# A change to a kernel

A Trainium2 kernel in raw Bass. Each change is traced through the code before it is run; then its result is given, and at the end why.

## The inputs

The reference program's inputs, by name, type and shape:

~~~text
x: float32 [3125, 64]
src: int32 [100000]
dst: int32 [100000]
edge_attr_32: float32 [100000, 32]
L1_gnn_We: float32 [32, 64]
L1_gnn_be: float32 [64]
L1_gnn_W1: float32 [64, 64]
L1_gnn_b1: float32 [64]
L1_gnn_gamma: float32 [64]
L1_gnn_beta: float32 [64]
L1_gnn_W2: float32 [64, 64]
L1_gnn_b2: float32 [64]
L2_gnn_W: float32 [64, 64]
L2_gnn_b: float32 [64]
L2_gnn_Wr: float32 [64, 64]
L2_gnn_br: float32 [64]
L3_gnn_W: float32 [64, 256]
L3_gnn_att_src: float32 [1, 4, 64]
L3_gnn_att_dst: float32 [1, 4, 64]
L3_gnn_bias: float32 [64]
~~~

## The kernel

This version passes the check below. Parts that the changes do not touch are left out, as marked.

~~~python
from contextlib import ExitStack
import concourse.bass as bass
from concourse import mybir
ALU = mybir.AluOpType
ACT = mybir.ActivationFunctionType
AX = mybir.AxisListType.X
F32 = mybir.dt.float32
F16 = mybir.dt.float16
BF16 = mybir.dt.bfloat16
I32 = mybir.dt.int32
P = 128
LO = 2048.0
# ... lines 13 to 15 left out
    def add(self, ins):
        ins.then_inc(self.sem, 1)
        self.n += 1
        return ins
    def here(self):
        self.eng.wait_ge(self.sem, self.base + self.n)
# ... lines 22 to 26 left out
def gnn_kernel(nc, x, dst, edges, We, be, W1, b1, gamma, beta, W2, b2, Wl, bl, Wr, br, Wg, att_s, att_d, bias_g, out):
    N, D = out.shape
# ... lines 29 to 43 left out
    H = att_s.shape[1]
# ... lines 45 to 50 left out
    XS = 256.0
    S1 = D + 1
# ... lines 53 to 59 left out
    NG = 5
    NT = T // NG
# ... lines 62 to 65 left out
    SEED = float(0x5F3759DF)
# ... lines 67 to 84 left out
    with ExitStack() as ctx:
# ... lines 86 to 160 left out
        F = sb("F", [P, T, 4 * S1], F16)
        FN = sb("FN", [P, T, 2 * S1], F16)
# ... lines 163 to 165 left out
        r1 = sb("r1", [P, NG, 2 * S1], F32)
# ... lines 167 to 173 left out
        rd = sb("rd", [P, NG], F32)
# ... lines 175 to 178 left out
        acc = xs
# ... lines 180 to 270 left out
        s_v3 = sem("s_v3")
# ... lines 272 to 310 left out
        def pairs_of(t0):
            return F[:, t0:t0 + NT, :].rearrange("p t (e l c) -> p (t e) l c", e=2, l=2)
        def unit(h, b, t):
            return (h * NG + b) * T + t
        TURN = {}
        for h_ in range(H):
            for b_ in range(NG):
                for j_ in range(NT):
                    TURN[h_, b_, j_] = (h_ * NG + b_) * NT + j_
        def before(h, b, j):
            mine = TURN[h, b, j]
            same = [n_ for (h_, b_, j_), n_ in TURN.items() if BANKS[b_][j_] == BANKS[b][j] and n_ < mine]
# ... lines 323 to 400 left out
        s_F = sem("s_F")
        s_post = sem("s_post")
        s_nad = sem("s_nad")
        s_M = sem("s_M")
        s_Mu = sem("s_Mu")
# ... lines 406 to 408 left out
        s_ring = sem("s_ring")
# ... lines 410 to 424 left out
        s_fhi = sem("s_fhi")
# ... lines 426 to 443 left out
        def _(sp):
# ... lines 445 to 465 left out
            for o_, i_ in ((w2[0:D, :], W2),
                           (w2[D:S1, :], b2[None, :]), (wlr[:, 0:D], Wl), (wlr[:, D:2 * D], Wr), (wg[0:D], Wg.rearrange("k (h d) -> k h d", h=H)),
                           (wg[D:P], Wg.rearrange("k (h d) -> k h d", h=H)),
                           (biases[:, 0], bl[None, :].to_broadcast([P, D])), (biases[:, 1], br[None, :].to_broadcast([P, D])),
                           (biases[:, 2], bias_g[None, :].to_broadcast([P, D]))):
# ... lines 471 to 479 left out
            for e, a_ in enumerate((att_s, att_d)):
                sp.dma_start(att[:, e], a_.to_broadcast([P, H, D])).then_inc(s_att, 16)
# ... lines 482 to 518 left out
            with sp.Else():
                sp.wait_ge(s_rowsout, 16)
                for blk in range(1, H * NG):
                    if blk >= 2:
                        sp.wait_ge(s_M, (blk - 1) * T)
                    else:
                        sp.wait_ge(s_whl, 1)
                    b_ = blk % NG
                    sp.dma_start(nadS[blk % 2], minus_dram[blk // NG:blk // NG + 1, b_ * NG * P:(b_ + 1) * NG * P].to_broadcast([P, NG * P])).then_inc(s_nadl[blk % 2], 16)
            for b in range(NG):
                t0 = b * NT
                sp.wait_ge(s_fin, b + 1)
                if b == NG - 1:
                    sp.dma_start(out[t0 * P:(t0 + FRONT) * P, :].rearrange("(t p) d -> p t d", p=P), acc[:, t0:t0 + FRONT, :]).then_inc(s_out, 16)
                    sp.wait_ge(s_end, 1)
                    sp.dma_start(out[(t0 + FRONT) * P:(T - 1) * P, :].rearrange("(t p) d -> p t d", p=P), acc[:, t0 + FRONT:T - 1, :]).then_inc(s_out, 16)
                    sp.wait_ge(s_end, 2)
                    sp.dma_start(out[(T - 1) * P:N, :], acc[0:LAST, T - 1, :]).then_inc(s_out, 16)
                else:
                    sp.dma_start(out[t0 * P:(t0 + NT) * P, :].rearrange("(t p) d -> p t d", p=P), acc[:, t0:t0 + NT, :]).then_inc(s_out, 16)
            sp.wait_ge(s_out, 16 * (NG + 2))
        @block.gpsimd
        def _(pool):
# ... lines 542 to 561 left out
            def side(kk, b):
# ... lines 563 to 565 left out
                pool.tensor_tensor(xc[:, b % 2, 0:n, :], xs[:, t0:t0 + n, :], nrm[:, 3, t0:t0 + n, None].to_broadcast([P, n, D]), ALU.mult).then_inc(s_xc, 1)
# ... lines 567 to 598 left out
            for b, (t0, n) in enumerate(BL):
# ... lines 600 to 606 left out
                pool.tensor_tensor(xc[:, b % 2, 0:n, :], xs[:, t0:t0 + n, :], biases[:, 0:1, :].to_broadcast([P, n, D]), ALU.add).then_inc(s_g, 1)
                pool.wait_ge(s_g, b + 2)
                pool.tensor_tensor(xc[:, b % 2, 0:n, :], xc[:, b % 2, 0:n, :], biases[:, 1:2, :].to_broadcast([P, n, D]), ALU.add).then_inc(s_xc, 1)
# ... lines 610 to 632 left out
        def _(act):
# ... lines 634 to 647 left out
            def positions(i, k):
                par = k % 2
                act.wait_ge(s_ki, i * 2 + (k + 1))
                act.activation(pl2[:, par], ki[:, 1, :, :, None].to_broadcast([P, WG, K, 2]), ACT.Copy).then_inc(s_pl, 1)
# ... lines 652 to 655 left out
            def low_attrs(i, k, u):
                w0, w1_ = HALVES[u]
                act.wait_ge(s_dif, i * 4 + (k * 2 + u + 1))
                act.activation(eahl[:, w0 * K:w1_ * K, DE:2 * DE], attrs(k % 2, w0, w1_), ACT.Copy, scale=LO).then_inc(s_lo, 1)
# ... lines 660 to 692 left out
            act.activation(w1[D:P, :], w1[D:P, :], ACT.Copy, scale=1.0 / LO).then_inc(s_wes, 1)
            act.activation(weS[DE:2 * DE, :], weS[DE:2 * DE, :], ACT.Copy, scale=1.0 / LO).then_inc(s_wes, 1)
# ... lines 695 to 701 left out
            def low(kk, b, extra=0):
                t0, n = BL[b]
                act.wait_ge(s_agg, kk * NB + (b + 1))
                if isinstance(kk, int) and kk >= 10:
                    if b >= 2 and kk == 12:
                        act.wait_ge(s_o, b - 1)
                    elif kk == 11 and b < 2:
# ... lines 709 to 713 left out
                act.activation(plo[:, b % 2, 0:n, :], bank[:, b, 0:n * 2 * D].rearrange("p (t c) -> p t c", c=2 * D)[:, :, D:2 * D], ACT.Copy, scale=1.0 / LO).then_inc(s_plo, 1)
# ... lines 715 to 747 left out
                act.activation(eaT[0:D, t0 * P:(t0 + n) * P], eaT[0:D, t0 * P:(t0 + n) * P], ACT.Relu, bias=bnv[:, 5:6], scale=bnv[:, 4:5]).then_inc(s_relu, 1)
            def root2(b):
                n = BL[b][1]
                act.wait_ge(s_var, NB + b + 1)
                act.activation(dev2(b)[:, 0:n], mv2(b)[:, 0:n, 1], ACT.Sqrt, bias=eps_c[:]).then_inc(s_sd, 1)
            def applied(b):
                t0, n = BL[b]
                act.wait_ge(s_rs, b + 1)
                for j in range(n):
                    last = act.activation(xs[:, t0 + j, :], sum2(b)[:, j, :], ACT.Identity, bias=shift2(b)[:, j:j + 1], scale=inv2(b)[:, j:j + 1])
                last.then_inc(s_ap, 1)
            for b in range(3):
                relu(b)
            root2(0)
            for b in range(NB):
                if b + 3 < NB:
                    relu(b + 3)
                if b + 1 < NB:
                    root2(b + 1)
                applied(b)
            for b in range(NB):
                low(11, b)
            def l2_take(b):
                n = BL[b][1]
                act.wait_ge(s_m7, b + 1)
                act.activation(zT[:, b % 2, 0:n * P], bank[:, 7, 0:n * P], ACT.Copy).then_inc(s_oT, 1)
            def high_x(b):
                t0, n = BL[b]
                act.wait_ge(s_x3, b + 1)
                act.activation(V[:, b % 2, 0:n, :], xs[:, t0:t0 + n, :], ACT.Copy, scale=LO).then_inc(s_xh, 1)
                act.activation(GH[:, 1, t0:t0 + n, 0:D], xs[:, t0:t0 + n, :], ACT.Copy).then_inc(s_xh, 1)
            def turned(b):
                t0, n = BL[b]
                act.wait_ge(s_xt, b + 1)
                act.activation(xT[:, t0 * P:(t0 + n) * P], bank[:, b, 0:n * P], ACT.Copy).then_inc(s_xT, 1)
            def high_f(h, g):
                gi = h * NG + g
                t0 = g * NT
                act.wait_ge(s_vx, gi + 1)
                if h:
                    act.wait_ge(s_Mu, unit(h - 1, NG - 1, t0 + NT - 1) + 1)
                act.activation(pairs_of(t0)[:, :, 0, :], Vx[gi % 2].rearrange("p t e c -> p (t e) c"), ACT.Copy, scale=1.0 / LO).then_inc(s_fhi, 1)
            def copy_nad():
                act.wait_ge(s_nad, 1)
                act.activation(nadS[0], pnad0, ACT.Copy).then_inc(s_nads, 1)
            for b in range(NB + 4):
                if b < NB:
                    low(12, b)
                if 1 <= b <= NB:
                    l2_take(b - 1)
                if 2 <= b < NB + 2:
                    root(2 * NB + b - 2, BL[b - 2][1])
                if 3 <= b < NB + 3:
                    high_x(b - 3)
                if b >= 4:
                    turned(b - 4)
                if b == 8:
                    copy_nad()
            act.activation(small[0:1, 61:62], onesP[0:1, :], ACT.Exp)
            act.wait_ge(s_arg, 1)
            act.activation(ex[:], ex[:], ACT.Exp, scale=1.0 / XS).then_inc(s_exp, 1)
            act.activation(small[0:1, 62:63], onesP[0:1, :], ACT.Sigmoid)
            high_f(0, 0)
            act.wait_ge(s_flag3, 1)
            dense3 = act.value_load(flag[0:1, 1:2], min_val=0, max_val=1)
            with act.If(dense3 == 1):
                def take(h, b):
                    act.wait_ge(s_Mu, unit(h, b, T - 1) + 1)
                    act.wait_ge(s_post, h * NG + b)
                    for j in range(NT):
                        t = b * NT + j
                        act.activation(r1[:, j], bank[:, BANKS[b][j], 0:2 * S1], ACT.Identity, scale=ex[:, 1, h, t:t + 1]).then_inc(s_c2, 1)
                for h in range(H):
                    for b in range(NG):
                        blk = h * NG + b
                        if blk:
                            act.wait_ge(s_nadl[blk % 2], 16 * ((blk + 1) // 2))
                        else:
                            act.wait_ge(s_nads, 1)
                        for t in range(T):
# ... lines 828 to 837 stand in the diff
                                if mi >= RB:
                                    act.wait_ge(s_Mu, mi - RB + 1)
                                    if unit_of(mi - RB) in APART:
                                        act.wait_ge(s_N, APART[unit_of(mi - RB)] + 1)
                                act.activation(Mr[:, mi % RB, :], nadS[blk % 2], ACT.Sigmoid, bias=steep[:, h, t:t + 1], scale=-STEEP / XS).then_inc(s_step, 1)
                act.activation(small[0:1, 63:64], onesP[0:1, :], ACT.Sqrt)
                act.wait_ge(s_post, H * NG - 1)
                for j in range(NT):
                    t = (NG - 1) * NT + j
                    act.wait_ge(s_Mu, unit(H - 1, NG - 1, T - LATE) + j + 1)
                    act.activation(r1[:, j], bank[:, BANKS[NG - 1][j], 0:2 * S1], ACT.Identity, scale=ex[:, 1, H - 1, t:t + 1]).then_inc(s_c2, 1)
                for part_, (a_, z_) in enumerate(((0, FRONT), (FRONT, NT))):
                    act.wait_ge(s_var, 3 * NB + part_ + 1)
                    act.activation(sd[:, a_:z_], mv[:, a_:z_, 1], ACT.Sqrt, bias=eps_c[:]).then_inc(s_sd, 1)
                act.wait_ge(s_rs, NB + 1)
                for j in range(FRONT):
                    t = (NG - 1) * NT + j
                    last = act.activation(acc[:, t, :], acc[:, t, :], ACT.Identity, bias=small[:, 40 + j:41 + j], scale=small[:, 32 + j:33 + j])
                last.then_inc(s_fin, 1)
            with act.Else():
                act.wait_ge(g_wa, 1)
                act.activation(g_ws[:, 2], g_ws[:, 1], ACT.Exp).then_inc(g_we, 1)
                with act.Fori(0, H) as h:
                    with act.Fori(0, GC) as ch:
                        act.wait_ge(g_wa, h * GC + (ch + 2))
                        act.activation(g_w[0:GE, 3 * H:4 * H], g_w[0:GE, 2 * H:3 * H], ACT.Exp).then_inc(g_we, 1)
                for b in range(NG):
                    root(3 * NB + b, NT)
        @block.vector
        def _(v):
            c = Count(v, s_v)
            c.add(v.memset(bound[:, 0:1], 0.0))
            c.add(v.memset(dsts[0:1, 0:ROW].bitcast(F32), 0.0))
            c.add(v.memset(jump[:, :, ROW:ROW + 1], float(ROW)))
            for k in range(8):
                c.here()
                c.add(v.tensor_scalar(bound[:, 2 ** k:2 ** (k + 1)], bound[:, 0:2 ** k], float(W * 2 ** k), None, ALU.add))
            c.here()
            v.sem_inc(s_bound, 1)
            v.wait_ge(s_wlo, 1)
            c.add(v.tensor_copy(wlo[:], bank[:, 2, 0:2]))
            c.here()
            v.tensor_scalar(ident, bound[:, 0:P], wlo[:, 0:1], None, ALU.is_equal).then_inc(s_ident, 1)
            v.wait_ge(s_first, 64)
            own_rows = dsts[:].rearrange("p (r c) -> p r c", c=ROW)
            c.add(v.tensor_copy(firsts[:], own_rows[:, 1:, 0]))
            v.tensor_tensor(jump[:, :, 0:ROW], own_rows[:, 1:], own_rows[:, 0:RC], ALU.subtract).then_inc(s_jump, 1)
            c.here()
            for k in range(RC):
                v.tensor_scalar(less[:, k], bound[0:RP], firsts[:, k:k + 1], None, ALU.is_gt).then_inc(s_less, 1)
            for b in range(2):
                v.wait_ge(s_rows, b + 1)
                v.tensor_copy(cnt[:, b:b + 1], bank[:, 6 + b, ROW:ROW + 1]).then_inc(s_cnt, 1)
                c.add(v.tensor_scalar(found[:], bank[:, 6 + b, 0:ROW], wlo[:, b:b + 1], None, ALU.is_lt, ALU.add, accum_out=cnt[:, 2 + b:3 + b]))
                c.here()
                v.sem_inc(s_cnt, 1)
                v.wait_ge(s_start, b + 1)
                v.tensor_scalar(starts_row[:, b * P:(b + 1) * P], bank[0:1, b, 0:P], -float(ROW), 0.0, ALU.add, ALU.max).then_inc(s_startrow, 1)
            v.wait_ge(s_iota, 7)
            def pairs(ap, n):
                return ap.rearrange("p (n e) -> p n e", e=2)[:, None, :, :].to_broadcast([P, n, ap.shape[1] // 2, 2])
            def along(one_hots, ramp, values):
                n = ramp.shape[1]
                v_ = values.rearrange("p w k -> p (w k)").rearrange("p (m e) -> p m e", e=2)[:, None, :, :].to_broadcast([P, n, NC // 2, 2])
                return v.tensor_tensor(one_hots.rearrange("p n (m e) -> p n m e", e=2), ramp[:, :, None, :].to_broadcast([P, n, NC // 2, 2]), v_, ALU.is_equal)
            def keys(i, k, step):
                par = k % 2
                edge = raw[:, par]
                c.here()
                if step == 0:
                    v.wait_ge(s_raw[par], i * (16 * WG) + 16 * WG * (k // 2 + 1))
                    if k:
                        v.wait_ge(s_pl, i * 2 + k)
                        v.wait_ge(s_ohj, i * 2 + k)
                    v.tensor_scalar(ki[:, 0], edge[:, :, :, 0], 7, None, ALU.arith_shift_right).then_inc(s_kt, 1)
                    c.add(v.tensor_tensor(dl16[:], edge[:, :, :, 1], woff[:], ALU.subtract))
                    v.tensor_scalar(ki[:, 1], edge[:, :, :, 0], 127, None, ALU.bitwise_and).then_inc(s_ki, 1)
                else:
                    v.wait_ge(s_kt, i * 2 + (k + 1))
                    c.add(v.scalar_tensor_tensor(key2[:, par], dl16[:, :, :, None].to_broadcast([P, WG, K, 2]), float(T), ki[:, 0, :, :, None].to_broadcast([P, WG, K, 2]), ALU.mult, ALU.add))
                    c.add(v.tensor_scalar(woff[:], woff[:], float(W * WG), None, ALU.add))
# ... lines 919 to 925 left out
            def build_unit(i, par, u):
# ... lines 927 to 930 left out
                for k in range(K):
                    half = WIDE[k] // 2
                    v.tensor_tensor(ohk[:, o:o + n, OK[k]:OK[k + 1]].rearrange("p w (n e) -> p w n e", e=2), pairs(iota_key[:, OK[k]:OK[k + 1]], n),
                                    key2[:, par, w0:w1_, k, None, :].to_broadcast([P, n, half, 2]), ALU.is_equal)
                v.tensor_tensor(ohp[:, o:o + n].rearrange("p w k (n e) -> p (w k) n e", e=2), pairs(iota_p[:], n * K),
                                pl2[:, par, w0:w1_].rearrange("p w k e -> p (w k) e")[:, :, None, :].to_broadcast([P, n * K, P // 2, 2]), ALU.is_equal).then_inc(s_oh, 1)
            def build_group(i, par, more):
                v.wait_ge(s_pl, i * 2 + (par + 1))
                c.here()
                for u in range(NU):
# ... lines 941 to 943 left out
                    elif more and u == 2:
# ... lines 945 to 947 left out
            for step in range(2):
                keys(0, 0, step)
# ... lines 950 to 958 left out
            def norms():
                c.add(v.reciprocal(nrm[:, 4:6, :], nrm[:, 0:2, :]))
                c.here()
                c.add(v.tensor_scalar(nrm[:, 7, :], nrm[:, 4, :], LO, None, ALU.mult))
            def more_norms():
# ... lines 964 to 966 left out
                c.add(v.tensor_scalar(nrm[:, 9, :], nd, LO, None, ALU.mult))
                c.here()
                c.add(v.tensor_scalar(nrm[:, 2, :], nrm[:, 6, :], 0.9 * LO, None, ALU.mult))
                c.add(v.tensor_tensor(nrm[:, 10, :], nrm[:, 9, :], nd, ALU.mult))
                c.add(v.tensor_scalar(nrm[:, 3, :], ns, 0.1 * LO, None, ALU.mult))
                c.here()
            def cols(row, t0, n):
                return nrm[:, row, t0:t0 + n, None].to_broadcast([P, n, D])
            def split(src, par, t0, n, shows=True):
                c.here()
                c.add(v.tensor_scalar(GH[:, par, t0:t0 + n, 0:D], src, 1.0 / LO, None, ALU.mult))
                c.here()
                last = v.scalar_tensor_tensor(GH[:, par, t0:t0 + n, D:2 * D], GH[:, par, t0:t0 + n, 0:D], -LO, src, ALU.mult, ALU.add)
# ... lines 980 to 983 left out
            def first(shows):
                for b, (t0, n) in enumerate(BL):
                    if not shows:
                        c.here()
                    elif b >= 2:
# ... lines 989 to 1009 left out
            c.add(v.tensor_scalar(chk1[:, 0:1], bank[0:1, 7, 256:257], float(E), None, ALU.is_equal))
            c.add(v.tensor_scalar(chk1[:, 1:2], bank[0:1, 7, 257:258], 0.0, None, ALU.is_equal))
            c.add(v.tensor_scalar(chk1[:, 3:4], bank[0:1, 7, 258:259], float(E), None, ALU.is_equal))
# ... lines 1013 to 1028 left out
            with v.If(dense == 0):
                v.wait_ge(g_cst, 5)
                with v.Fori(0, GC) as ch:
# ... lines 1032 to 1040 left out
                    v.tensor_scalar(g_ea[0:GE, DE:2 * DE], g_tmp[0:GE, :], LO, None, ALU.mult).then_inc(g_vA, 1)
# ... lines 1042 to 1096 left out
            def weights(step):
                if step == 0:
# ... lines 1099 to 1103 left out
                    c.add(v.memset(part[D:P, 0:1], 1.0 / LO))
# ... lines 1105 to 1111 left out
                elif step == 1:
                    c.add(v.tensor_scalar(w32[:, 0:H * D], wg.rearrange("p h d -> p (h d)"), XS, None, ALU.mult))
                    c.add(v.tensor_scalar(w32[:, H * D:GS + H], wa.rearrange("p e h -> p (e h)"), XS, None, ALU.mult))
# ... lines 1115 to 1121 left out
                elif step == 2:
                    c.here()
                    v.tensor_scalar(nad_w[:], whl[:, :, GS:GS + 1].to_broadcast([P, 2, P]), -1.0, None, ALU.mult).then_inc(s_whl, 1)
# ... lines 1125 to 1139 left out
            def norm(m, y, n, o):
# ... lines 1141 to 1151 left out
                c.add(v.reciprocal(small[:, 32:32 + n], sd[:, 0:n]))
# ... lines 1153 to 1158 left out
            for b, (t0, n) in enumerate(BL):
# ... lines 1160 to 1166 left out
                c.add(v.tensor_scalar(V[:, b % 2, 0:n, :], xb, LO, None, ALU.mult))
# ... lines 1168 to 1177 left out
            c.add(v.reciprocal(bnv[:, 3:4], bnv[:, 2:3]))
# ... lines 1179 to 1199 left out
            def l1_scales(b):
# ... lines 1201 to 1203 left out
                c.add(v.reciprocal(inv2(b)[:, 0:n], dev2(b)[:, 0:n]))
# ... lines 1205 to 1223 left out
                c.add(v.tensor_tensor(V[:, b % 2, 0:n, :], s_, cols(10, t0, n), ALU.mult))
                split(V[:, b % 2, 0:n, :], 0, t0, n)
            general_hop(12)
            def low_x(b):
                t0, n = BL[b]
                v.wait_ge(s_xh, 2 * b + 2)
                v.scalar_tensor_tensor(GH[:, 1, t0:t0 + n, D:2 * D], GH[:, 1, t0:t0 + n, 0:D], -LO, V[:, b % 2, 0:n, :], ALU.mult, ALU.add).then_inc(s_xl, 1)
            v.wait_ge(s_cst, 3)
            v.memset(own16, XS ** 0.5).then_inc(s_own, 1)
            for b in range(NB + 3):
                if b < NB:
                    t0, n = BL[b]
                    s_ = sums(12, b, False)
                    if b >= 2:
                        v.wait_ge(s_m7, b - 1)
                    v.tensor_tensor(z[:, b % 2, 0:n, 0:D], s_, cols(5, t0, n), ALU.mult).then_inc(s_o, 1)
                    own = bass.AP(C[:].tensor, C[:].offset + t0 * (TP + P), [list(C[:].ap[0]), [TP + P, n], [1, P]])
                    v.tensor_tensor(own, own, ident16[:, None, :].to_broadcast([P, n, P]), ALU.add).then_inc(s_self, 1)
                if 2 <= b < NB + 2:
                    t0, n = BL[b - 2]
                    v.wait_ge(s_y, NB + b - 1)
                    v.wait_ge(s_xc, 9 * NB + b - 1)
                    if b >= 4:
                        v.wait_ge(s_xl, b - 3)
                    v.tensor_tensor(V[:, b % 2, 0:n, :], bank[:, b - 2, 0:n * D].rearrange("p (t d) -> p t d", d=D), xc[:, b % 2, 0:n, :], ALU.add).then_inc(s_xcu, 1)
                    v.wait_ge(s_xcu, 9 * NB + b - 1 + 2)
                    norm(2 * NB + b - 2, V[:, b % 2, 0:n, :], n, xs[:, t0:t0 + n, :]).then_inc(s_x3, 1)
                if b >= 3:
                    low_x(b - 3)
            v.wait_ge(s_asad, 1)
            c.add(v.tensor_copy(asad[:].rearrange("p e h t -> p (e h) t"), pas.rearrange("p (t e) -> p e t", e=2 * H)))
            c.here()
            c.add(v.tensor_reduce(amax[:, 0, 0:H], asad[:, 0], AX, ALU.max))
            c.add(v.tensor_reduce(amax[:, 0, H:2 * H], asad[:, 0], AX, ALU.min))
            c.add(v.tensor_scalar(minus_d[:], asad[:, 1], -1.0, None, ALU.mult))
            c.here()
            v.tensor_scalar(amax[:, 0, H:2 * H], amax[:, 0, H:2 * H], -1.0, None, ALU.mult).then_inc(s_am, 1)
            c.add(v.tensor_scalar(steep[:], asad[:, 0], STEEP / XS, None, ALU.mult))
            v.wait_ge(s_A, 1)
            Ab = amax[:, 1, 0:H, None].to_broadcast([P, H, T])
            c.add(v.tensor_tensor(ex[:, 0], asad[:, 0], Ab, ALU.subtract))
            c.add(v.tensor_tensor(ex[:, 1], asad[:, 1], Ab, ALU.add))
            c.add(v.tensor_tensor(chk1[:, 0:H], amax[0:1, 1, 0:H], amax[0:1, 1, H:2 * H], ALU.add))
            c.here()
            c.add(v.tensor_scalar(ex[:, 2:4], ex[:, 0:2], 0.2, None, ALU.mult))
            c.add(v.tensor_reduce(chk1[:, 4:5], chk1[:, 0:H], AX, ALU.max))
            c.here()
            c.add(v.tensor_tensor(mx, ex[:, 1], ex[:, 3], ALU.max))
            c.add(v.tensor_scalar(chk1[:, 6:7], chk1[:, 4:5], WIDEST * XS, None, ALU.is_le))
            c.here()
            gd = ex[:].rearrange("p (a b) h t -> p a b (h t)", b=2)[:, :, 1]
            v.tensor_tensor(gd, gd, mx.rearrange("p h t -> p (h t)")[:, None, :].to_broadcast([P, 2, H * T]), ALU.subtract).then_inc(s_arg, 1)
            c.add(v.tensor_scalar(chk1[:, 7:8], wmax[:], 900.0, None, ALU.is_le))
            c.here()
            c.add(v.tensor_tensor(chk1[:, 5:6], chk1[:, 6:7], chk1[:, 7:8], ALU.mult))
            c.here()
            c.add(v.tensor_tensor(chk1[:, 4:5], chk1[:, 5:6], flag[:, 0:1], ALU.mult))
            c.here()
            v.tensor_copy(flag[:, 1:2], chk1[:, 4:5]).then_inc(s_flag3, 1)
            v.wait_ge(s_exp, 1)
            c.add(v.tensor_scalar(E2[:, 0], E2[:, 0], LO, None, ALU.mult))
            c.add(v.tensor_scalar(E2[:, 1], E2[:, 1], -LO, None, ALU.mult))
            c.here()
            def scaled(h, g):
                gi = h * NG + g
                t0 = g * NT
                v.wait_ge(s_xw, gi + 1)
                if gi >= 2:
                    v.wait_ge(s_F, gi - 1)
                v.tensor_tensor(Vx[gi % 2], pxw[:, :, None, :].to_broadcast([P, NT, 2, S1]),
                                E2[:, :, h, t0:t0 + NT].rearrange("p e t -> p t e")[:, :, :, None].to_broadcast([P, NT, 2, S1]), ALU.mult).then_inc(s_vx, 1)
            scaled(0, 0)
            v.wait_ge(s_nad, 2)
            v.tensor_copy(minus_row[:], bank[0:H * T, 1, 0:P]).then_inc(s_minusrow, 1)
            v.wait_ge(s_flag3, 1)
            dense3 = v.value_load(flag[0:1, 1:2], min_val=0, max_val=1)
            main, c = c, Count(v, s_v3)
            with v.If(dense3 == 1):
                def low_f(h, g):
                    gi = h * NG + g
# ... lines 1304 to 1328 stand in the diff
                        v.wait_ge(s_post, (H - 1) * NG + b + 1)
                        for j in range(NT):
                            c.add(v.bn_stats(small[:, 6 * j:6 * j + 6], acc[:, t0 + j, :]))
                    elif step == 1:
                        c.here()
                        for j in range(NT):
                            c.add(v.bn_aggr(mv[:, j, :], small[:, 6 * j:6 * j + 6]))
                        c.here()
                        c.add(v.tensor_scalar(nw[:, 0], mv[:, :, 1], EPS, None, ALU.add))
                        c.here()
                        c.add(v.tensor_scalar(nw[:, 1].bitcast(I32), nw[:, 0].bitcast(I32), 1, None, ALU.arith_shift_right))
                        c.here()
                        c.add(v.tensor_scalar(nw[:, 2].bitcast(I32), nw[:, 1].bitcast(I32), -1.0, SEED, ALU.mult, ALU.add))
                    elif step < 5:
                        c.here()
                        c.add(v.tensor_tensor(nw[:, 3], nw[:, 2], nw[:, 2], ALU.mult))
                        c.here()
                        c.add(v.scalar_tensor_tensor(nw[:, 1], nw[:, 3], -0.5, nw[:, 0], ALU.mult, ALU.mult))
                        c.here()
                        c.add(v.scalar_tensor_tensor(nw[:, 2], nw[:, 1], 1.5, nw[:, 2], ALU.add, ALU.mult))
                    else:
                        c.here()
                        for j in range(NT):
                            last = v.tensor_scalar(acc[:, t0 + j, :], acc[:, t0 + j, :], mv[:, j, 0:1], nw[:, 2, j:j + 1], ALU.subtract, ALU.mult)
                            if j < NT - 1:
                                c.add(last)
                        last.then_inc(s_fin, 1)
                def complement(h, b, t):
                    ni = APART[h, b, t]
                    v.wait_ge(s_M, unit(h, b, t) + 1)
                    if ni >= RN:
# ... lines 1360 to 1365 stand in the diff
                    for b in range(NG):
                        blk = h * NG + b
                        for t in range(T):
# ... lines 1369 to 1386 stand in the diff
                                if t == 14:
# ... lines 1388 to 1397 stand in the diff
                            else:
                                if blk:
                                    v.wait_ge(s_nadl[blk % 2], 16 * ((blk + 1) // 2))
                                else:
                                    v.wait_ge(s_nads, 1)
                                if mi >= RB:
                                    v.wait_ge(s_Mu, mi - RB + 1)
                                    if unit_of(mi - RB) in APART:
                                        v.wait_ge(s_N, APART[unit_of(mi - RB)] + 1)
                                v.scalar_tensor_tensor(Mr[:, mi % RB, :], nadS[blk % 2], asad[:, 0, h, t:t + 1], C[:, t, b * NT * P:(b + 1) * NT * P], ALU.is_lt, ALU.mult).then_inc(s_M, 1)
                            if t and apart(h, b, t - 1):
                                complement(h, b, t - 1)
                def tile_in(j):
                    t = (NG - 1) * NT + j
                    v.wait_ge(s_c2, TURN[H - 1, NG - 1, j] + 1)
                    v.scalar_tensor_tensor(r1[:, j], bank[:, BANKS[NG - 1][j], 2 * S1:4 * S1], ex[:, 3, H - 1, t:t + 1], r1[:, j], ALU.mult, ALU.add).then_inc(s_ring, 1)
                def joined(a_, z_):
                    v.wait_ge(s_ring, TURN[H - 1, NG - 1, z_ - 1] + 1)
                    c.add(v.scalar_tensor_tensor(q[:, a_:z_], r1[:, a_:z_, S1:2 * S1], 1.0 / LO, r1[:, a_:z_, 0:S1], ALU.mult, ALU.add))
                    c.here()
                    c.add(v.tensor_scalar(rd[:, a_:z_], q[:, a_:z_, D], 1e-16 * XS, float(H), ALU.add, ALU.mult))
                def shares(a_, z_):
                    c.here()
                    c.add(v.reciprocal(rd[:, a_:z_], rd[:, a_:z_]))
                def added(a_, z_):
                    c.here()
                    for j in range(a_, z_):
                        t = (NG - 1) * NT + j
                        c.add(v.scalar_tensor_tensor(acc[:, t, :], q[:, j, 0:D], rd[:, j:j + 1], acc[:, t, :], ALU.mult, ALU.add))
                def moments(a_, z_):
                    c.here()
                    for j in range(a_, z_):
                        c.add(v.bn_stats(small[:, 6 * j:6 * j + 6], acc[:, (NG - 1) * NT + j, :]))
                    c.here()
                    for j in range(a_, z_):
                        last = v.bn_aggr(mv[:, j, :], small[:, 6 * j:6 * j + 6])
                        if j < z_ - 1:
                            c.add(last)
                    last.then_inc(s_var, 1)
                def inverse(a_, z_, m):
                    v.wait_ge(s_var, m)
                    v.wait_ge(s_sd, m)
                    c.add(v.reciprocal(small[:, 32 + a_:32 + z_], sd[:, a_:z_]))
                    c.here()
                for j in range(FRONT):
                    tile_in(j)
                joined(0, FRONT)
                tile_in(FRONT)
                shares(0, FRONT)
                added(0, FRONT)
                for j in range(FRONT + 1, NT):
                    tile_in(j)
                moments(0, FRONT)
                joined(FRONT, NT)
                shares(FRONT, NT)
                inverse(0, FRONT, 3 * NB + 1)
                v.scalar_tensor_tensor(small[:, 40:40 + FRONT], mv[:, 0:FRONT, 0], -1.0, small[:, 32:32 + FRONT], ALU.mult, ALU.mult).then_inc(s_rs, 1)
                added(FRONT, NT)
                moments(FRONT, NT)
                inverse(FRONT, NT, 3 * NB + 2)
                for j in range(FRONT, NT):
                    t = (NG - 1) * NT + j
                    v.tensor_scalar(acc[:, t, :], acc[:, t, :], mv[:, j, 0:1], small[:, 32 + j:33 + j], ALU.subtract, ALU.mult).then_inc(s_end, 1)
            with v.Else():
                v.wait_ge(g_cst3, 5)
                v.wait_ge(s_nads, 1)
                v.wait_ge(s_fhi, 1)
                x_ = Count(v, g_vX)
                for t in range(T):
                    v.wait_ge(g_xt, t + 1)
                    v.tensor_copy(eaT[0:D, t * P:(t + 1) * P], bank[0:D, 2 + t % 2, 0:P]).then_inc(g_xtc, 1)
                    v.wait_ge(g_xw, t + 1)
                    x_.add(v.tensor_copy(asad[:].rearrange("p e h t -> p (e h) t")[:, :, t], bank[:, t % 2, H * D:GS + H]))
                    v.tensor_copy(g_tabs[:, t, 0:H * D], bank[:, t % 2, 0:H * D]).then_inc(g_xwt, 1)
                x_.here()
                x_.add(v.tensor_copy(g_nm, asad[:, 0].rearrange("p h t -> p t h")))
                x_.add(v.tensor_copy(g_tabd[:, :, H:2 * H], asad[:, 1].rearrange("p h t -> p t h")))
                v.wait_ge(g_xwt, T)
                v.tensor_copy(g_tabs[:, :, H * D:GS], asad[:, 0].rearrange("p h t -> p t h")).then_inc(g_tabs_r, 1)
                x_.here()
                with v.Fori(0, GC) as ch:
# ... lines 1479 to 1485 left out
                    with v.Fori(0, T) as t:
# ... lines 1487 to 1489 left out
                        v.tensor_tensor(g_val, g_R, g_pen[:, None, :].to_broadcast([P, H, GE]), ALU.add).then_inc(g_vM, 1)
# ... lines 1491 to 1506 left out
                y_.add(v.tensor_tensor(acc[:], acc[:], biases[:, 2:3, :].to_broadcast([P, T, D]), ALU.add))
# ... lines 1508 to 1511 left out
                with v.Fori(0, H) as h:
# ... lines 1513 to 1536 left out
                    v.tensor_tensor(g_t2, g_tabs[:, :, bass.ds(h * D, D)], w_.to_broadcast([P, T, D]), ALU.mult).then_inc(g_acc, 1)
# ... lines 1538 to 1541 left out
                    v.tensor_scalar(g_num[:, :, D:S1], g_num[:, :, D:S1], 1e-16, float(H), ALU.add, ALU.mult).then_inc(g_acc, 1)
                    v.wait_ge(g_acc, k_ + 8)
                    v.reciprocal(g_t2[:, :, 0:1], g_num[:, :, D:S1]).then_inc(g_acc, 1)
                    v.wait_ge(g_acc, k_ + 9)
                    v.tensor_tensor(g_num[:, :, 0:D], g_num[:, :, 0:D], g_t2[:, :, 0:1].to_broadcast([P, T, D]), ALU.mult).then_inc(g_acc, 1)
                    v.wait_ge(g_acc, k_ + 10)
                    v.tensor_tensor(acc[:], acc[:], g_num[:, :, 0:D], ALU.add).then_inc(g_acc, 1)
                    v.wait_ge(g_acc, k_ + 11)
                c = Count(v, g_vF)
                for b in range(NG):
                    norm(3 * NB + b, acc[:, b * NT:(b + 1) * NT, :], NT, acc[:, b * NT:(b + 1) * NT, :]).then_inc(*((s_fin, 1) if b < NG - 1 else (s_end, 2)))
# ... lines 1553 to 1555 left out
        def _(pe):
# ... lines 1557 to 1879 left out
            with pe.If(dense3 == 1):
                def plain(k, t_, t, start):
                    pe.matmul(bank[:, k, 2 * S1:4 * S1], C[:, t, t_ * P:(t_ + 1) * P], FN[:, t, :], start=start, stop=False)
                def masked(k, mi, j, t, a_, z_, start):
                    return pe.matmul(bank[:, k, a_:z_], Mr[:, mi % RB, j * P:(j + 1) * P], F[:, t, a_:z_], start=start, stop=t == T - 1)
                xw(0, 1)
                pe.wait_ge(s_self, NB)
                for h in range(H):
                    for b in range(NG):
                        t0 = b * NT
                        blk = h * NG + b
                        ahead = T if b else EARLY if h else 0
                        lead = 2 if blk else 0
                        if b == 0 and h:
                            pe.wait_ge(s_F, blk + 3)
                        if blk == 1:
                            pe.wait_ge(s_minusrow, 1)
                        for j in range(lead):
                            if before(h, b, j):
                                pe.wait_ge(s_ring, before(h, b, j))
# ... lines 1900 to 1911 left out
                        for t in range(T - LATE if last_block else T):
                            mi = unit(h, b, t)
                            if b == 0 and t >= ahead and t % NT == 0:
                                pe.wait_ge(s_F, blk + t // NT + 1)
                            if blk == 0 and t in (2, 6, 10):
                                xw(0, 2 + t // 4)
                            elif blk and b == 0 and t in (1, 8):
                                xw(h, 3 + t // 8)
                            elif h < H - 1 and b == NG - 2 and t in (2, 10):
                                xw(h + 1, t // 10)
                            elif h < H - 1 and b == NG - 1 and t == 1:
                                xw(h + 1, 2)
                            if t == 0:
                                for j in range(lead, NT):
                                    if before(h, b, j):
                                        pe.wait_ge(s_ring, before(h, b, j))
                            elif not apart(h, b, t):
# ... lines 1929 to 1931 left out
                            for j in range(1 if t in sooner(h, b) else 0, NT):
# ... lines 1933 to 1935 left out
                                elif t == 0 and j < lead:
                                    masked(k, mi, j, t, 0, 2 * S1, False)
                                    last = masked(k, mi, j, t, 2 * S1, 4 * S1, False)
                                elif t == 0:
# ... lines 1940 to 1944 left out
                            if t and apart(h, b, t - 1):
                                ni = APART[h, b, t - 1]
                                pe.wait_ge(s_N, ni + 1)
                                for j in range(NT):
                                    last = pe.matmul(bank[:, BANKS[b][j], 2 * S1:4 * S1], Nr[ni % RN][:, j * P:(j + 1) * P], F[:, t - 1, 2 * S1:4 * S1], start=False, stop=False)
# ... lines 1950 to 1959 left out
            with pe.Else():
# ... lines 1961 to 1973 left out
                with pe.Fori(0, GC) as ch:
                    pe.wait_ge(g_gaths, ch * 16 + 16)
                    pe.wait_ge(g_R_r, ch + 1)
                    for h in range(H):
                        pe.matmul(bank[:, 0, h * GE:(h + 1) * GE], g_rs[0:GE, H * D + h:H * D + h + 1].to_broadcast([GE, P]), ident[0:GE, 0:GE], start=h == 0, stop=h == H - 1)
                    pe.matmul(bank[:, 1, 0:GE], g_sd[0:GE, 1:2].to_broadcast([GE, P]), ident[0:GE, 0:GE], start=True, stop=True).then_inc(g_Rp, 1)
# ... lines 1980 to 2007 left out
    after = _np.zeros((512, packed["edges"].shape[1]), packed["edges"].dtype)
# ... lines 2009 to 2021 left out
~~~

## The check

Each version is built for the chip and then run in the instruction-level simulator with its race detector on. The run must end, and the outputs must be finite and agree with the reference within bounds. A version can fail by a data race, a semaphore race, a deadlock, NaN or inf, wrong values, a read of memory that it has not written, or a refusal by the build. The simulator fills memory that was never written with NaN and refuses most reads of bytes that still belong to an earlier tile.

## Change 1, to the kernel above

~~~diff
--- before.py
+++ after.py
@@ -828,10 +828,10 @@
                             mi = unit(h, b, t)
                             if t == 4 and blk:
                                 take((blk - 1) // NG, (blk - 1) % NG)
-                            if blk == 0 and t in (1, 6, 11, 16):
+                            if blk == 0 and t in (1, 8, 13, 18):
                                 high_f(0, (t + 4) // 5)
-                            if blk and b == 0 and t in (9, 16):
-                                high_f(h, 3 + t // 16)
+                            if blk and b == 0 and t in (11, 18):
+                                high_f(h, 3 + t // 18)
                             if b == NG - 1 and h < H - 1 and t in (11, 16, 21):
                                 high_f(h + 1, (t - 11) // 5)
                             if by_act(h, b, t):
@@ -1304,25 +1304,32 @@
                     t0 = g * NT
                     v.wait_ge(s_fhi, gi + 1)
                     c.add(v.scalar_tensor_tensor(pairs_of(t0)[:, :, 1, :], pairs_of(t0)[:, :, 0, :], -LO, Vx[gi % 2].rearrange("p t e c -> p (t e) c"), ALU.mult, ALU.add))
+                def plain_f(g):
+                    t0 = g * NT
                     c.here()
-                    v.tensor_scalar(FN[:, t0:t0 + NT, :], F[:, t0:t0 + NT, 2 * S1:4 * S1], -1.0, None, ALU.mult).then_inc(s_F, 1)
+                    v.tensor_scalar(FN[:, t0:t0 + NT, :].rearrange("p t (l c) -> p l t c", l=2), F[:, t0:t0 + NT, 2 * S1:4 * S1].rearrange("p t (l c) -> p l t c", l=2), -1.0, None, ALU.mult).then_inc(s_F, 1)
                 def evicted(h, b):
                     for j in range(NT):
                         t = b * NT + j
                         v.wait_ge(s_c2, TURN[h, b, j] + 1)
                         v.scalar_tensor_tensor(r1[:, j], bank[:, BANKS[b][j], 2 * S1:4 * S1], ex[:, 3, h, t:t + 1], r1[:, j], ALU.mult, ALU.add).then_inc(s_ring, 1)
-                def post(h, b):
+                def post(h, b, step):
                     t0 = b * NT
-                    v.wait_ge(s_ring, TURN[h, b, NT - 1] + 1)
-                    c.add(v.scalar_tensor_tensor(q, r1[:, :, S1:2 * S1], 1.0 / LO, r1[:, :, 0:S1], ALU.mult, ALU.add))
-                    c.here()
-                    c.add(v.tensor_scalar(rd[:], q[:, :, D], 1e-16 * XS, float(H), ALU.add, ALU.mult))
-                    c.here()
-                    c.add(v.reciprocal(rd[:], rd[:]))
-                    c.here()
-                    c.add(v.tensor_tensor(q[:, :, 0:D], q[:, :, 0:D], rd[:, :, None].to_broadcast([P, NT, D]), ALU.mult))
-                    c.here()
-                    v.tensor_tensor(acc[:, t0:t0 + NT, :], acc[:, t0:t0 + NT, :], q[:, :, 0:D], ALU.add).then_inc(s_post, 1)
+                    if step == 0:
+                        v.wait_ge(s_ring, TURN[h, b, NT - 1] + 1)
+                        c.add(v.scalar_tensor_tensor(q, r1[:, :, S1:2 * S1], 1.0 / LO, r1[:, :, 0:S1], ALU.mult, ALU.add))
+                    elif step == 1:
+                        c.here()
+                        c.add(v.tensor_scalar(rd[:], q[:, :, D], 1e-16 * XS, float(H), ALU.add, ALU.mult))
+                    elif step == 2:
+                        c.here()
+                        c.add(v.reciprocal(rd[:], rd[:]))
+                    elif step == 3:
+                        c.here()
+                        c.add(v.tensor_tensor(q[:, :, 0:D], q[:, :, 0:D], rd[:, :, None].to_broadcast([P, NT, D]), ALU.mult))
+                    else:
+                        c.here()
+                        v.tensor_tensor(acc[:, t0:t0 + NT, :], acc[:, t0:t0 + NT, :], q[:, :, 0:D], ALU.add).then_inc(s_post, 1)
                 def final(b, step):
                     t0 = b * NT
                     if step == 0:
@@ -1360,6 +1367,7 @@
                         v.wait_ge(s_Nu, ni - RN + 1)
                     v.tensor_tensor(Nr[ni % RN], Mr[:, unit(h, b, t) % RB, :], C[:, t, b * NT * P:(b + 1) * NT * P], ALU.subtract).then_inc(s_N, 1)
                 low_f(0, 0)
+                plain_f(0)
                 scaled(0, 1)
                 v.wait_ge(s_self, NB)
                 for h in range(H):
@@ -1369,18 +1377,22 @@
                             mi = unit(h, b, t)
                             if t == 4 and blk:
                                 evicted((blk - 1) // NG, (blk - 1) % NG)
-                            if t == 5 and blk:
-                                post((blk - 1) // NG, (blk - 1) % NG)
+                            if 5 <= t < 10 and blk:
+                                post((blk - 1) // NG, (blk - 1) % NG, t - 5)
                             if blk == 0:
                                 if t in (5, 10, 15):
                                     scaled(0, (t + 5) // 5)
-                                elif t in (2, 7, 12, 17):
+                                elif t in (2, 8, 13, 18):
                                     low_f(0, (t + 3) // 5)
+                                elif t in (3, 9, 14, 19):
+                                    plain_f((t + 2) // 5)
                             elif b == 0:
                                 if t in (8, 15):
                                     scaled(h, 2 + t // 7)
-                                elif t in (11, 18):
+                                elif t in (12, 18):
                                     low_f(h, 2 + t // 9)
+                                elif t in (13, 19):
+                                    plain_f(2 + t // 9)
                             if b == NG - 2 and h < H - 1 and t in (10, 15):
                                 scaled(h + 1, (t - 10) // 5)
                             if b == NG - 1 and h < H - 1:
@@ -1388,10 +1400,12 @@
                                     scaled(h + 1, 2)
                                 elif t in (12, 17, 22):
                                     low_f(h + 1, (t - 12) // 5)
+                                elif t in (13, 18, 23):
+                                    plain_f((t - 13) // 5)
                             if h == 0 and b == 0 and t == 14:
                                 c.add(v.tensor_tensor(acc[:], acc[:], biases[:, 2:3, :].to_broadcast([P, T, D]), ALU.add))
-                            if h == H - 1 and b >= 1 and t in (8, 10, 12, 14, 16, 18):
-                                final(b - 1, (t - 8) // 2)
+                            if h == H - 1 and b >= 1 and t in (10, 12, 14, 16, 18, 20):
+                                final(b - 1, (t - 10) // 2)
                             if by_act(h, b, t):
                                 v.wait_ge(s_step, steps(h, b, t))
                                 v.tensor_tensor(Mr[:, mi % RB, :], Mr[:, mi % RB, :], C[:, t, b * NT * P:(b + 1) * NT * P], ALU.mult).then_inc(s_M, 1)
~~~

### Trace

Step 1. Hunks in order.
- ACT: `high_f` in block 0 moves from t (1,6,11,16) to (1,8,13,18). In a later head's b == 0 it moves from (9,16) to (11,18). It touches F, Vx, s_vx, s_Mu, s_fhi.
- DVE defs: `low_f` loses its second half, which becomes `plain_f(g)` with a rearranged `tensor_scalar` F→FN and the s_F increment. `post` is cut into steps 0 to 4 on r1, q, rd, acc, s_ring, s_post.
- `plain_f(0)` is added after `low_f(0, 0)`.
- Loop: `post` runs at t 5..9. `low_f` goes to (2,8,13,18) and (12,18), with `plain_f` at (3,9,14,19), (13,19) and (13,18,23).
- `final` goes from t 8..18 to 10..20.

Step 2. Index arithmetic.
- `high_f(0,(t+4)//5)`: 1→1, 8→2, 13→3, 18→4.
- `3 + t // 18`: 11→3, 18→4.
- `low_f(0,(t+3)//5)`: 2→1, 8→2, 13→3, 18→4.
- `plain_f((t+2)//5)`: 3→1, 9→2, 14→3, 19→4.
- Heads above 0: `2 + t // 9` gives 12→3, 18→4 for low and 13→3, 19→4 for plain.
- Last block: `(t-13)//5` gives 13→0, 18→1, 23→2, beside low at 12, 17, 22.
- `final`: `(t-10)//2` gives 0..5.
Every group gets one low and one plain, in ascending order, so s_F still counts groups 1, 2, 3 and so on. T is not printed, but passing code already uses t = 22; the remaining question is whether t = 23 exists. T is a multiple of NG = 5 and above 22, so T is at least 25 and 23 is reached.

Step 3. Does FN read F before the low half lands? `low_f` ends in `c.add(...)`, and `plain_f` opens with `c.here()`, which waits s_v3 for every counted instruction, the low write included. The high half is not read by the fresh write, since columns 2*S1:4*S1 cover the second e pair, both its l halves. That high half comes from ACT, and low_f's `v.wait_ge(s_fhi, gi + 1)` precedes on the same queue. RAW is ordered.

Step 4. Is Vx reused too early or waited on for ever? `scaled` waits `s_F >= gi - 1`.
- Block 0: scaled(0,2) at t=5 needs 1 (plain 0, before the loop). scaled(0,3) at t=10 needs 2 (plain 1 at t=3). scaled(0,4) at t=15 needs 3 (plain 2 at t=9).
- Last block of a head: the branch `if t == 14` runs scaled(h+1,2), gi = 5(h+1)+2, needing 5(h+1)+1. That is plain_f(0) of the new head, now at t=13. It is one trip ahead, so there is no self-wait.
- Next head b=0: scaled(h,3) at t=8 needs 5h+2, plain at t=18 of the former block. scaled(h,4) at t=15 needs 5h+3, plain at t=23 of the former block.
Each s_F implies the matching low_f finished, through `c.here()`, so the Vx WAR holds.

Step 5. ACT against DVE.
- Block 0: high_f(0,2) at ACT t=8 needs s_vx 3, given at DVE t=5. DVE t=8 needs s_fhi 3. ACT's own steps before t=8 wait on PE at mi-RB.
- high_f(0,3) at 13 needs DVE t=10, and high_f(0,4) at 18 needs DVE t=15; DVE waits for them at 13 and 18.
- Heads above 0: ACT 11 needs DVE 8, DVE 12 needs ACT 11; ACT 18 needs DVE 15, DVE 18 needs ACT 18. In that last pair the high_f call stands ahead of ACT's own step for t=18, and DVE's low_f stands ahead of its multiply, so neither blocks the other.

Step 6. PE against DVE. In block 0 PE waits s_F ≥ 2, 3, 4, 5 at t = 5, 10, 15, 20. The increments come at DVE trips 3, 9, 14, 19, each before the mask of the same trip. Those DVE trips wait on PE only for earlier work: scaled(0,3) at DVE 10 needs xw at PE t=6, and scaled(0,4) at DVE 15 needs xw at PE t=10, which needs s_F 3 from trip 9. No cycle.
For h > 0, `pe.wait_ge(s_F, blk + 3)` needs plain 2 at trip 23 of the former block. That trip comes before the DVE waits on anything of the new block. For t=15 and 20 the increments are at 13 and 19. EARLY and lines 1900 to 1911 are left out; the meaning of an s_F count has not changed.

Step 7. WAR on F and FN at a head change. high_f(h+1, g) waits `s_Mu` for unit t0+NT-1 of the last block, and low_f follows s_fhi. FN is now overwritten one or two trips later than before, behind the same chain. PE's exact FN read lines are partly left out, but the new write lies after every wait the old one had.

Step 8. `post` in steps. Step 0 waits s_ring for the last tile of the block and writes q. Steps 1 to 4 each begin with `c.here()`, so q→rd→rd→q→acc are each semaphore-ordered. The Trainium skill's Vector engine page says the pipeline flush alone does not make such a read safe; here every one has a wait.
Can r1 be overwritten between steps? Only step 0 reads it, and ACT's `take` waits `s_post >= h*NG+b`, raised by step 4 at t=9, long before the next take at t=4.
Can q be overwritten while uncounted step 4 reads it? The next step 0 follows s_ring, which follows s_c2, which follows take's s_post wait. Closed.

Step 9. What runs between the steps: scaled at t=8 of b=0, scaled/low_f at t=5, 8 of block 0 (no post there), mask products and complements. Could q share storage with Vx? Its definition is left out. In block NG-1, though, post ran at t=5 while Vx held scaled(h+1,0) and scaled(h+1,1) from block NG-2, unread until t=12 and 17. Sharing either buffer would have corrupted that version, so this suspicion falls. Masks and Nr are in flight across trips anyway, and rd is its own tensor.

Step 10. `final(b-1,0)` waits `s_post >= (H-1)*NG + b`. For b=1 that is post of block (H-1)*NG, whose step 4 is issued at t=9 of this block. final now starts at t=10, after it on the same queue. At the old t=8 this would have hung; the shift covers it. The last step at t=20 leaves small, mv and nw free before `moments`, whose `c.here()` and intervening waits cover counted reads. The last uncounted tile normalisation of final reads mv; after it `added(0, FRONT)` and further counted work follow before `bn_aggr`, and that arrangement is kept.
The bias add on acc at block 0, t=14 is counted, and the first post step 4 comes at block 1, t=9, after `c.here()`.

Step 11. New operand shape. F[..., 2*S1:4*S1] viewed `p t (l c) -> p l t c` is [P, 2, NT, S1] with steps S1, 4*S1, 1; FN is [P, 2, NT, S1] with steps S1, 2*S1, 1. Partition plus three free dims fits a tensor_scalar, and both sides name the same elements one for one. Both are fp16 in SBUF and element-aligned, with no overlap between them. The outermost free size of 2 allows a two-port mode, which can contend with GpSimd. If S1 is odd, the second l halves start off a 4-byte boundary, which the skill ties to speed mode and not to legality.

Step 12. Callers. `post` is called once with three arguments, the tail uses `joined`, and every printed `low_f` has its `plain_f`. ACT's tail `s_post >= H*NG - 1` is met by the step at t=9 of the last block.

Step 13. Weighing. No fault is found on the printed lines. The riskiest new order is scaled(h+1,2) at t=14 against plain_f(0) at t=13, closed by `elif t in (13, 18, 23)` preceding t=14. Next is q living over five trips, closed by each step's `c.here()` and take's s_post wait. The remainder is unseen PE lines and aliases. The forecast is a pass.

Verdict before the run: it passes the check (chance of passing: 88 in 100).

### Result

The version passed the check.

## Why change 1 passed

A near version failed with a data race:

~~~text
RaceCondition: Single-core race (core 0)
WRITE(F) without proper synchronization with prior op READ(F) which is PE instruction #10646, but this WRITE is only synchronized with PE instructions through #10637.
Prior Instruction I-18787 :  PE Matmult out=[dt.float32@bank_set+2560:[[4096, 128], [1, 260]]] in=[dt.float16@F_set:[[6500, 128], [1, 260]], dt.float16@Mr_set+512:[[3840, 128], [1, 128]]] start_tensor_calc=True stop_tensor_calc=False tile_size=(128, 128) tile_position=(0, 0)  update:S[s_Mu]++1
[cut]
~~~

From that version to this one:

~~~diff
--- before.py
+++ after.py
@@ -1384,7 +1384,7 @@
                                     scaled(0, (t + 5) // 5)
                                 elif t in (2, 8, 13, 18):
-                                    low_f(0, (t + 2) // 5)
+                                    low_f(0, (t + 3) // 5)
                                 elif t in (3, 9, 14, 19):
-                                    plain_f((t + 1) // 5)
+                                    plain_f((t + 2) // 5)
                             elif b == 0:
                                 if t in (8, 15):
~~~

The easiest place to break was the group index once `low_f` and `plain_f` sit at trips of their own. `low_f(0, (t + 3) // 5)` at t = 2, 8, 13, 18 gives groups 1, 2, 3, 4, and `plain_f((t + 2) // 5)` at 3, 9, 14, 19 gives the same. Group 0 is done once, before the loop.

The near version's `(t + 2) // 5` gives 0, 2, 3, 4 at the same trips, and its `(t + 1) // 5` gives 0, 2, 3, 4. Group 0 was thus rewritten at t = 2 and group 1 skipped. The second write still passes `v.wait_ge(s_fhi, gi + 1)`, since with gi = 0 that asks for 1. Nothing there waits for PE.

The message shows the reader: `F_set` at offset 0 with 260 columns is tile 0, `Mr_set+512` is j = 4, and it updates `s_Mu`. That is likely the `masked` matmul of block 0, t = 0. The writer is not named; likely it is `low_f(0, 0)` repeated.

In this version each block-0 write goes to a group PE has not yet been released to by `pe.wait_ge(s_F, blk + t // NT + 1)`. The rule comes from the code and the message: a rewrite of F needs a wait on its readers.

On a chip. No chip run of this version is shown, and a pass in the simulator leaves that open.

The trace in hindsight. The forecast was right. Step 2 decided it, by computing every group index, and step 6 tied the counts to PE's waits. The row length 6500 over 260 gives 25 tiles, so step 2's inference that t = 23 exists holds.

Step 9 is false in "unread until t=12 and 17": `high_f` on ACT reads `Vx[gi % 2]` at t = 11 and 16, before `low_f` does. Post at t = 5 still precedes `low_f`'s own reads of `Vx` at 12 and 17 on the same queue, so its conclusion about sharing stands.

Step 3 is false in "The high half is not read by the fresh write": `plain_f` reads columns `2 * S1:4 * S1`, which hold the high half of the second e pair as well as the low. Its order stands, since `low_f`'s `s_fhi` wait comes earlier on the same queue.

Step 7 rested on left-out PE lines for the reads of FN, and step 6 left `EARLY` and lines 1900 to 1911 open. The pass settles those doubts for the simulator only.

To carry over. When one scheduled helper is split into two at shifted trips, evaluate each call's index formula at every listed trip. Check that each group is written once, in the order the semaphore count assumes, since a repeated group can pass its own wait and overwrite data another engine is reading.
